# A change to a kernel

A Trainium2 kernel in raw Bass. Each change is traced through the code before it is run; then its result is given, and at the end why.

## The inputs

From the reference program:

~~~python
kernel_name = 'mk_hybrid_d1_jaxref_r4_a3fcd7'
~~~

The reference program's inputs, by name, type and shape:

~~~text
L0_attn_a_hidden_states: float32 [8, 512, 256]
L0_attn_a_Wq: float32 [256, 256]
L0_attn_a_bq: float32 [256]
L0_attn_a_Wk: float32 [256, 256]
L0_attn_a_bk: float32 [256]
L0_attn_a_Wv: float32 [256, 256]
L0_attn_a_bv: float32 [256]
L0_attn_a_Wo: float32 [256, 256]
L0_attn_a_bo: float32 [256]
L0_attn_b_conv_w: float32 [256, 1, 4]
L0_attn_b_conv_b: float32 [256]
L0_attn_b_x_proj_dt_w: float32 [64, 256]
L0_attn_b_dt_proj_w: float32 [256, 64]
L0_attn_b_dt_proj_b: float32 [256]
L0_attn_b_B_proj_w: float32 [16, 256]
L0_attn_b_C_proj_w: float32 [16, 256]
L0_attn_b_A_log: float32 [256, 16]
L0_attn_b_D_param: float32 [256]
L0_ffn_router_w: float32 [256, 8]
L0_ffn_w1: float32 [8, 256, 512]
L0_ffn_w3: float32 [8, 256, 512]
L0_ffn_w2: float32 [8, 512, 256]
~~~

## The kernel

This version passes the check below. Parts that the changes do not touch are left out, as marked.

~~~python
from contextlib import ExitStack
import concourse.bass as bass
from concourse import mybir
F32 = mybir.dt.float32
BF16 = mybir.dt.bfloat16
I32 = mybir.dt.int32
ALU = mybir.AluOpType
ACT = mybir.ActivationFunctionType
AX = mybir.AxisListType
P = 128
B, S, H = 8, 512, 256
NH, HD = 16, 16
T = B * S
NT = T // P
QT = S // P
HC = H // P
E, F = 8, 512
# ... lines 18 to 25 stand in the diff
MTILES = ROUTED // P + E - 1
MTILES += MTILES % 2
SPARE = MTILES - ROUTED // P
ROWS = E * CAP + SPARE * P
LB = 4
RB = 8
NS, RANK, TAPS = 16, 64, 4
BCR = 2 * NS
MASKED = -1e30
BIG = 3.0e38
LN_EXP = 'natural_log_exp_and_others'
MAGIC = 12582912.0
CF_ID, CF_TRI, CF_ONE = 0, P, 2 * P
CF_IOTA = 3 * P
CF_FRESH = CF_IOTA + QT * E
CF_REGION = CF_FRESH + QT * E
CF_PART = CF_REGION + E
CF_TB = CF_PART + 1
CF_N = CF_TB + MTILES * E
CB_ID, CB_MT, CB_MR, CB_SEL = 0, 128, 256, 384
CB_N = CB_SEL + BCR * P
def rows(v, n):
    return v.rearrange("(a n) -> a n", a=1).to_broadcast([P, n])
def build_attention(nc, sems, x, cf, cb, d, eps, way, rest, x_rest):
    ident = cf[:, CF_ID:CF_ID + P]
    ident_b = cb[:, CB_ID:CB_ID + P]
    mask_t = cb[:, CB_MT:CB_MT + P]
    mask_r = cb[:, CB_MR:CB_MR + P]
    KOFF = [0, 512, 896, 1152]
    PTW = 1280
    HG = 32
    with ExitStack() as ctx:
        def sb(name, shape, dt=F32):
            return ctx.enter_context(nc.sbuf_tensor(name, shape, dt))
        def ps(name, shape):
            return ctx.enter_context(nc.psum_tensor(name, shape, F32))
        used = []
        def sem(name):
            used.append(sems.enter_context(nc.semaphore(name)))
            return used[-1]
        wqkvo = sb("wqkvo", [P, 4, HC, H])
        qkbias = sb("qkbias", [P, 4])
        vbias = sb("vbias", [P, H])
        obias = sb("obias", [P, H])
        stats = sb("at_stats", [P, QT, 6])
        mv = sb("at_mv", [P, QT, 2])
        lnvar = sb("at_lnvar", [P, QT])
        rstd = sb("at_rstd", [P, QT])
        pause = sb("at_pause", [P, 1])
        xh = sb("at_xh", [P, QT, H])
        xT = sb("at_xT", [P, HC, S])
        qk32 = sb("qk32", [P, 4, S])
        parts = sb("parts", [P, SPLITS, 4, S], BF16)
        KS = [sb(f"KS{i}", [MROWS, NH, S], BF16) for i in range(2)]
        QS = [sb(f"QS{i}", [MROWS, NH, S], BF16) for i in range(2)]
        V = [sb(f"V{i}", [P, QT, NH, HG]) for i in range(2)]
        rowmax = sb("rowmax", [P, QT, NH])
        m32 = sb("m32", [NH, S])
        mparts = sb("mparts", [NH, SPLITS, S], BF16)
        probs = [sb(f"probs{i}", [P, PTW]) for i in range(4)]
        recip = sb("recip", [P, 2, QT, 4])
        oT = sb("oT", [P, S])
        attn = sb("attn", [P, QT, H])
        attnT = sb("attnT", [P, HC, S])
        scr = nc.dram_tensor("qk_parts", [2, SPLITS, 4, P, S], BF16).ap()
        sc = [ps(f"sc{i}", [P, 512]) for i in range(3)]
        mx = [ps(f"mx{i}", [P, 512]) for i in range(2)]
        O = ps("O", [P, 512])
        misc = [ps(f"misc{i}", [P, 512]) for i in range(2)]
        w_in = sem("w_in")
        ones_set = sem("ones_set")
        stat_done = sem("stat_done")
        var_ready = sem("var_ready")
        ln_done = sem("ln_done")
        rstd_ready = sem("rstd_ready")
        xh_ready = sem("xh_ready")
        xT_psum = sem("xT_psum")
        xT_ready = sem("xT_ready")
        qk_psum = sem("qk_psum")
        qk_evac = sem("qk_evac")
        qk_rest1 = sem("qk_rest1")
# ... lines 107 to 113 stand in the diff
        mx_read = sem("mx_read")
        mT_psum = sem("mT_psum")
        mT_evac = sem("mT_evac")
        m_rest1 = sem("m_rest1")
        m_part2 = sem("m_part2")
        m_part3 = sem("m_part3")
        m_stacked = sem("m_stacked")
        sc_psum = sem("sc_psum")
        exp_done = sem("exp_done")
        pv_done = sem("pv_done")
        oT_evac = sem("oT_evac")
        o_turned = sem("o_turned")
        recip_done = sem("recip_done")
        o_read = sem("o_read")
        aT_psum = sem("aT_psum")
        aT_evac = sem("aT_evac")
        wo_psum = sem("wo_psum")
        wo_sum = sem("wo_sum")
        wo_evac = sem("wo_evac")
        NW = 7
        way.begin(sems, ctx, [misc[1], misc[0]], misc[0], attnT)
        def schedule(eng, norm, project, values, maxima, attend):
            for b in range(2):
                norm(b)
                project(b, b)
                values(b, b)
            maxima(0, 0)
            attend(0, 0, True, True)
            with eng.Fori(0, (B - 4) // 2) as it:
                for par in range(2):
                    attend(2 * it + 1 + par, 1 - par, True, True)
            attend(B - 3, 1, True, True)
            attend(B - 2, 0, True, False)
            attend(B - 1, 1, False, False)
# ... lines 148 to 154 stand in the diff
                return range(0)
            a = (slot - FIRST_SLOT) * PER_SLOT
            return range(a, min(a + PER_SLOT, len(units)))
        block = ctx.enter_context(nc.Block())
        @block.sync
        def _(sp):
            for i, w in enumerate(("Wq", "Wk", "Wv", "Wo")):
                sp.dma_start(wqkvo[:, i], d[w].rearrange("(c p) n -> p c n", p=P)).then_inc(w_in, 16)
            sp.dma_start(qkbias[:, :], d["bqk"]).then_inc(w_in, 16)
            sp.dma_start(vbias[:, :], rows(d["bv"], H)).then_inc(w_in, 16)
            sp.dma_start(obias[:, :], rows(d["bo"], H)).then_inc(w_in, 16)
# ... lines 166 to 187 stand in the diff
                    sp.dma_start(QS[par][KROWS + s:KROWS + s + 1], mparts[:, s, :]).then_inc(m_stacked, 16)
            def norm(b):
                pass
            def project(b, par):
                store_parts(b, par)
                stack(b, par)
            def values(b, par):
                pass
            def attend(b, par, nxt, more):
                if nxt:
                    maxima(b + 1, 1 - par)
                if more:
                    store_parts(b + 2, par)
                    stack(b + 2, par)
            schedule(sp, norm, project, values, maxima, attend)
        @block.gpsimd
        def _(pool):
            def norm(b):
                pass
            def project(b, par):
                pass
            def values(b, par):
                pass
            def maxima(b, par):
                pool.wait_ge(mT_evac, b + 1)
                nc.gpsimd.tensor_tensor(m32[:, :], m32[:, :], mparts[:, 0, :], ALU.subtract).then_inc(m_rest1, 1)
                pool.wait_ge(m_part2, b + 1)
                nc.gpsimd.tensor_tensor(mparts[:, 2, :], m32[:, :], mparts[:, 1, :], ALU.subtract).then_inc(m_part3, 1)
            def attend(b, par, nxt, more):
                if not isinstance(b, int) or b >= 1:
                    way.scatter(pool, b - 1, 1 - par)
                if nxt:
                    maxima(b + 1, 1 - par)
            way.start_pool(pool)
            schedule(pool, norm, project, values, maxima, attend)
            way.scatter(pool, B - 1, (B - 1) % 2)
        @block.scalar
        def _(act):
            def norm(b):
                act.wait_ge(var_ready, b + 1)
                nc.scalar.activation(lnvar[:, :], mv[:, :, 1], ACT.Ln, bias=eps[:, 0:1]).then_inc(ln_done, 1)
                act.wait_ge(ln_done, b + 1)
                nc.scalar.activation(rstd[:, :], lnvar[:, :], ACT.Exp, scale=-0.5).then_inc(rstd_ready, 1)
            def turned(b):
                for c in range(HC):
                    act.wait_ge(xT_psum, HC * b + c + 1)
                    nc.scalar.copy(xT[:, c, :], misc[1 - c][:, :]).then_inc(xT_ready, 1)
            def queries_keys(b, js):
                if not isinstance(b, int) or b >= 1:
                    act.wait_ge(qk_part3, b)
                    act.wait_ge(parts_out, 16 * b)
                for j in js:
                    act.wait_ge(qk_psum, 4 * b + j + 1)
                    nc.scalar.activation(parts[:, 0, j, :], misc[1 - j % 2][:, :], ACT.Identity, bias=qkbias[:, j:j + 1])
                    nc.scalar.activation(qk32[:, j, :], misc[1 - j % 2][:, :], ACT.Identity, bias=qkbias[:, j:j + 1]).then_inc(qk_evac, 1)
            def project(b, par):
                turned(b)
                queries_keys(b, range(4))
            def values(b, par):
                pass
            def first_part(b):
                act.wait_ge(mT_psum, b + 1)
                if not isinstance(b, int) or b >= 1:
                    act.wait_ge(m_stacked, 16 * SPLITS * b)
                nc.scalar.mul(mparts[:, 0, :], misc[0][0:NH, :], -1.0)
                nc.scalar.mul(m32[:, :], misc[0][0:NH, :], -1.0).then_inc(mT_evac, 1)
            def second_part(b):
                act.wait_ge(m_rest1, b + 1)
                nc.scalar.copy(mparts[:, 1, :], m32[:, :]).then_inc(m_part2, 1)
            def maxima(b, par):
                first_part(b)
                second_part(b)
            def group_out(b, g):
                act.wait_ge(pv_done, NH * b + 4 * g + 4)
                if g or not isinstance(b, int) or b >= 1:
                    act.wait_ge(o_turned, NH // 4 * b + g)
                nc.scalar.copy(oT[:, :], O[:, :]).then_inc(oT_evac, 1)
            def attend(b, par, nxt, more):
                for h in range(NH):
                    if h >= 4 or not isinstance(b, int) or b >= 1:
                        act.wait_ge(pv_done, NH * b + h - 3)
                    for n, (c0, c1) in enumerate(((0, 512), (512, 896), (896, 1280))):
                        act.wait_ge(sc_psum, 3 * (NH * b + h) + n + 1)
                        nc.scalar.activation(probs[h % 4][:, c0:c1], sc[n][:, 0:c1 - c0], ACT.Exp,
                                             scale=HD ** -0.5).then_inc(exp_done, 1)
# ... lines 273 to 287 left out
                    if nxt and h == MAXIMA_SLOT:
                        first_part(b + 1)
                    if nxt and h == MAXIMA_SLOT + 1:
                        second_part(b + 1)
                group_out(b, NH // 4 - 1)
# ... lines 293 to 301 left out
        def _(dve):
# ... lines 303 to 321 left out
            def values(b, par):
                if not isinstance(b, int) or b >= 2:
                    dve.wait_ge(pv_done, NH * (b - 1))
                for n in range(2):
                    dve.wait_ge(v_psum, 2 * b + n + 1)
                    nc.vector.tensor_tensor(
                        V[par][:, 2 * n:2 * n + 2, :, 0:HD],
                        misc[1 - n][:, :].rearrange("p (i h e) -> p i h e", i=2, h=NH),
                        vbias[:, :].rearrange("p (a h e) -> p a h e", a=1, h=NH).to_broadcast([P, 2, NH, HD]),
                        ALU.add).then_inc(v_evac, 1)
            def unit(b, u):
                h, n, i = units[u]
                dve.wait_ge(mx_psum, len(units) * b + u + 1)
                nc.vector.tensor_reduce(rowmax[:, i, h:h + n], mx[u % 2][:, 0:n * (i + 1) * P].rearrange("p (h k) -> p h k", h=n),
                                        AX.X, ALU.max).then_inc(mx_read, 1)
            def split(b, step):
# ... lines 338 to 349 left out
            def project(b, par):
                for step in range(3):
                    split(b, step)
            def maxima(b, par):
                for u in range(len(units)):
                    unit(b, u)
            def group(b, g):
                o = misc[g % 2][:, :].rearrange("p (i h e) -> p i h e", i=QT, h=4)
                dve.wait_ge(o_turned, NH // 4 * b + g + 1)
                if g == 0 and (not isinstance(b, int) or b >= 1):
                    dve.wait_ge(aT_psum, HC * b)
                nc.vector.reciprocal(recip[:, g % 2], o[:, :, :, HD]).then_inc(recip_done, 1)
                dve.wait_ge(recip_done, NH // 4 * b + g + 1)
                a = attn[:, :, 64 * g:64 * g + 64].rearrange("p i (h e) -> p i h e", h=4)
                nc.vector.tensor_tensor(a, o[:, :, :, 0:HD],
                                        recip[:, g % 2].rearrange("p i (h a) -> p i h a", a=1).to_broadcast([P, QT, 4, HD]),
                                        ALU.mult).then_inc(o_read, 1)
            def attend(b, par, nxt, more):
                for h in range(NH):
                    if nxt:
# ... lines 370 to 375 left out
                    if more and h in SPLIT_SLOTS:
                        split(b + 2, SPLIT_SLOTS.index(h))
# ... lines 378 to 388 left out
                group(b, NH // 4 - 1)
                for n in range(2):
# ... lines 391 to 395 left out
                    nc.vector.tensor_tensor(
                        xb, xb, obias[:, :].rearrange("p (a e) -> p a e", a=1).to_broadcast([P, 2, H]),
                        ALU.add).then_inc(wo_sum, 1)
                if more:
                    values(b + 2, par)
            for i in range(2):
                nc.vector.memset(KS[i][KROWS:MROWS], 1.0).then_inc(ones_set, 1)
                nc.vector.memset(V[i][:, :, :, HD:HG], 0.0).then_inc(ones_set, 1)
                dve.wait_ge(ones_set, 3 * i + 2)
                nc.vector.memset(V[i][:, :, :, HD:HD + 1], 1.0).then_inc(ones_set, 1)
            dve.wait_ge(w_in, 16 * NW)
            way.start_dve(dve)
            schedule(dve, norm, project, values, maxima, attend)
            dve.wait_ge(wo_sum, 2 * B)
            way.stats(dve, B - 1)
            way.normalize(dve, B - 1, (B - 1) % 2)
            way.choose(dve, B - 1)
            way.place(dve, B - 1, (B - 1) % 2)
        @block.tensor
        def _(pe):
            def turn_tokens(b):
                pe.wait_ge(xh_ready, b + 1)
                if isinstance(b, int) and b < 2:
                    if b:
                        pe.wait_ge(v_evac, 2 * b)
                else:
                    pe.wait_ge(o_read, NH // 4 * (b - 2) + 2)
                for c in range(HC):
                    for i in range(QT):
                        last = nc.tensor.transpose(misc[1 - c][:, i * P:(i + 1) * P], xh[:, i, c * P:(c + 1) * P], ident)
                    last.then_inc(xT_psum, 1)
            def queries_keys(b, js):
                for j in js:
                    if j < 2:
                        pe.wait_ge(xT_ready, HC * b + 2)
                    else:
                        pe.wait_ge(qk_evac, 4 * b + j - 1)
                    for c in range(HC):
                        last = nc.tensor.matmul(misc[1 - j % 2][:, :], wqkvo[:, j // 2, c, (j % 2) * P:(j % 2 + 1) * P],
                                                xT[:, c, :], start=c == 0, stop=c == HC - 1)
                    last.then_inc(qk_psum, 1)
            def norm(b):
                pass
            def project(b, par):
                turn_tokens(b)
                queries_keys(b, range(4))
            def values(b, par):
                for n in range(2):
                    if isinstance(b, int) and b < 2:
                        pe.wait_ge(qk_evac, 4 * b + n + 3)
                    else:
                        pe.wait_ge(wo_evac, 2 * (b - 2) + n + 1)
                    for i in range(2):
                        for c in range(HC):
                            t = 2 * n + i
                            last = nc.tensor.matmul(misc[1 - n][:, i * H:(i + 1) * H], xT[:, c, t * P:(t + 1) * P],
                                                    wqkvo[:, 2, c, :], start=c == 0, stop=c == HC - 1)
                    last.then_inc(v_psum, 1)
            def unit(b, par, u):
                h0, n, i = units[u]
                if u >= 2 or not isinstance(b, int) or b >= 1:
                    pe.wait_ge(mx_read, len(units) * b + u - 1)
                w = (i + 1) * P
                for j in range(n):
                    nc.tensor.matmul(mx[u % 2][:, j * w:(j + 1) * w], QS[par][0:KROWS, h0 + j, i * P:w], KS[par][0:KROWS, h0 + j, 0:w],
                                     start=True, stop=False)
                    last = nc.tensor.matmul(mx[u % 2][:, j * w + i * P:(j + 1) * w], ident_b, mask_r, start=False, stop=True)
                last.then_inc(mx_psum, 1)
            def turn_maxima(b):
                pe.wait_ge(mx_read, len(units) * (b + 1))
                if isinstance(b, int) and b == 0:
                    pe.wait_ge(v_evac, 4)
                else:
                    pe.wait_ge(o_read, NH // 4 * b - 1)
                for i in range(QT):
# ... lines 471 to 478 stand in the diff
                for n, kts in enumerate(((0,), (1,), (2, 3))):
                    if n:
                        ahead(2)
                    if h >= 1 or not isinstance(b, int) or b >= 1:
                        pe.wait_ge(exp_done, 3 * (NH * b + h - 1) + n + 1)
                    at = 0
                    for kt in kts:
                        w = S - kt * P
                        nc.tensor.matmul(sc[n][:, at:at + w], KS[par][:, h, kt * P:(kt + 1) * P], QS[par][:, h, kt * P:S],
                                         start=True, stop=False)
                        last = nc.tensor.matmul(sc[n][:, at:at + P], ident_b, mask_t, start=False, stop=True)
                        at += w
                    last.then_inc(sc_psum, 1)
            def weigh(b, par, h0):
                pe.wait_ge(exp_done, 3 * (NH * b + h0 + 2))
                if h0 % 4 == 0 and (h0 or not isinstance(b, int) or b >= 1):
                    pe.wait_ge(oT_evac, NH // 4 * b + h0 // 4)
                for kt in range(QT):
                    for h in (h0, h0 + 1):
                        r = slice(HG * (h % 4), HG * (h % 4) + HG)
                        last = nc.tensor.matmul(O[r, kt * P:S], V[par][:, kt, h, :],
                                                probs[h % 4][:, KOFF[kt]:KOFF[kt] + S - kt * P],
                                                start=kt == 0, stop=kt == QT - 1, skip_group_check=True)
                last.then_inc(pv_done, 2)
            def turn_heads(b, g, more):
                pe.wait_ge(oT_evac, NH // 4 * b + g + 1)
                if g == 0:
                    if isinstance(b, int) and b == 0:
                        pe.wait_ge(v_evac, 4)
                    else:
                        pe.wait_ge(way.placed, b)
                elif g >= 2:
                    pe.wait_ge(o_read, NH // 4 * b + g - 1)
                    if more:
                        pe.wait_ge(qk_evac, 4 * (b + 2) + 4)
                for i in range(QT):
                    last = nc.tensor.transpose(misc[g % 2][:, i * P:(i + 1) * P], oT[:, i * P:(i + 1) * P], ident)
                last.then_inc(o_turned, 1)
# ... lines 517 to 527 stand in the diff
                    ahead(2)
                    if h and h % 2 == 0:
                        weigh(b, par, h - 2)
                    ahead(8)
                    if more and h == XT_SLOT:
                        turn_tokens(b + 2)
                    if more and h == Q_SLOT:
                        queries_keys(b + 2, range(2))
                    if more and h == K_SLOT:
                        queries_keys(b + 2, range(2, 4))
                    if not isinstance(b, int) or b >= 1:
                        if h == 1:
                            if nxt:
                                pe.wait_ge(v_evac, 2 * (b + 2))
                            else:
                                pe.wait_ge(wo_evac, 2 * b)
                            way.turn(pe, b - 1, 1 - par)
                        if h == 2:
                            way.logits(pe, b - 1)
                        if h == 4:
                            way.count(pe, b - 1)
                    if h % 4 == 1 and h > 1:
                        turn_heads(b, h // 4 - 1, more)
                    if nxt and h == MAXIMA_SLOT:
                        turn_maxima(b + 1)
                weigh(b, par, NH - 2)
                turn_heads(b, NH // 4 - 1, more)
                pe.wait_ge(o_read, NH // 4 * (b + 1))
                if nxt:
                    pe.wait_ge(mT_evac, b + 2)
                for c in range(HC):
                    for i in range(QT):
                        last = nc.tensor.transpose(misc[1 - c][:, i * P:(i + 1) * P], attn[:, i, c * P:(c + 1) * P], ident)
                    last.then_inc(aT_psum, 1)
                pe.wait_ge(aT_evac, HC * (b + 1))
                for n in range(2):
                    for i in range(2):
                        for c in range(HC):
                            t = 2 * n + i
                            last = nc.tensor.matmul(misc[1 - n][:, i * H:(i + 1) * H], attnT[:, c, t * P:(t + 1) * P],
                                                    wqkvo[:, 3, c, :], start=c == 0, stop=c == HC - 1)
                    last.then_inc(wo_psum, 1)
                if more:
                    values(b + 2, par)
            pe.wait_ge(w_in, 16 * NW)
            pe.wait_ge(ones_set, 6)
            pe.wait_ge(way.router_in, 16)
            schedule(pe, norm, project, values, maxima, attend)
            pe.wait_ge(wo_evac, 2 * B)
            way.turn(pe, B - 1, (B - 1) % 2)
            way.logits(pe, B - 1)
            way.count(pe, B - 1)
    return used + way.used
def normalize_on_act(nc, act, to, x, b, mv, rstd, minus, shift, step, count):
    nc.scalar.activation(minus[:, :], rstd[:, :], ACT.Identity, scale=-1.0).then_inc(step, 1)
    act.wait_ge(step, 2 * count + 1)
    for i in range(QT):
        last = nc.scalar.activation(shift[:, i:i + 1], mv[:, i, 0:1], ACT.Identity, scale=minus[:, i:i + 1])
    last.then_inc(step, 1)
    act.wait_ge(step, 2 * count + 2)
    for i in range(QT):
        last = nc.scalar.activation(to[:, i, :], x[:, QT * b + i, :], ACT.Identity, scale=rstd[:, i:i + 1],
                                    bias=shift[:, i:i + 1])
    return last
class Router:
    CHOOSE, PLACE = 12, 9
    def __init__(self, nc, keep_sems, keep, tag, x, cf, eps, zero, xs, scattered):
        def sb(name, shape, dt=F32):
            return keep.enter_context(nc.sbuf_tensor(f"{tag}_{name}", shape, dt))
        self.tag, self.zero, self.scattered = tag, zero, scattered
        self.router = sb("router", [P, HC, E])
        self.slots = [sb(f"slots{c}", [P, NT], I32) for c in range(2)]
        self.weights = [sb(f"weights{c}", [P, NT]) for c in range(2)]
        self.tile_expert = sb("tile_expert", [P, MTILES], I32)
# ... lines 602 to 605 left out
        self.router_in, self.step_end, self.pads_ready, self.pads_in, self.gap_ready, self.ratio_ready = (
            keep_sems.enter_context(nc.semaphore(f"{tag}_{name}"))
# ... lines 608 to 615 left out
        self.part = cf[:, CF_PART:CF_PART + 1]
        self.tiles = cf[:, CF_TB:CF_TB + MTILES * E].rearrange("p (t e) -> p t e", e=E)
    def begin(self, sems, ctx, turn_banks, logit_bank, xT=None):
        nc = self.nc
        def sb(name, shape, dt=F32):
            return ctx.enter_context(nc.sbuf_tensor(f"{self.tag}_{name}", shape, dt))
        def sem(name):
            self.used.append(sems.enter_context(nc.semaphore(f"{self.tag}_{name}")))
            return self.used[-1]
        self.used = []
# ... lines 626 to 633 left out
        self.xh = [sb(f"xh{i}", [P, QT, H]) for i in range(2)]
        self.xT = sb("xT", [P, HC, S]) if xT is None else xT
# ... lines 636 to 662 left out
    def end(self, ctx):
        nc = self.nc
        def sb(name, shape, dt=F32):
            return ctx.enter_context(nc.sbuf_tensor(f"{self.tag}_{name}", shape, dt))
# ... lines 667 to 701 left out
    def choose(self, dve, r):
# ... lines 703 to 708 left out
        def over_e(a):
            return a.rearrange("p (t a) -> p t a", a=1).to_broadcast([P, QT, E])
# ... lines 711 to 725 left out
    def place(self, dve, r, par):
# ... lines 727 to 737 left out
        then(nc.vector.tensor_tensor(self.run[:, :, :], self.run[:, :, :],
                                     self.free[:, :].rearrange("p (e a) -> p e a", a=1).to_broadcast([P, E, QT]), ALU.add))
# ... lines 740 to 752 left out
    def finish_dve(self, dve):
# ... lines 754 to 760 left out
        then(nc.vector.tensor_tensor(self.padf[:, :], self.free[:, :], self.part.to_broadcast([P, E]), ALU.add))
# ... lines 762 to 767 left out
        then(nc.vector.tensor_tensor(self.tcmp[:, :, :], self.tiles,
                                     self.ends[:, :].rearrange("p (a e) -> p a e", a=1).to_broadcast([P, MTILES, E]), ALU.is_ge))
# ... lines 770 to 773 left out
        then(nc.vector.tensor_tensor(self.cmp[:, :, :, :], self.slotr[:, :, :].rearrange("p c (t a) -> p c t a", a=1).to_broadcast(shape),
                                     self.region[:, 1:E].rearrange("p (a b e) -> p a b e", a=1, b=1).to_broadcast(shape), ALU.is_ge))
        then(nc.vector.tensor_tensor(self.cmp[:, :, :, :], self.cmp[:, :, :, :],
                                     self.delta[:, 0:E - 1].rearrange("p (a b e) -> p a b e", a=1, b=1).to_broadcast(shape), ALU.mult))
# ... lines 778 to 782 left out
        then(nc.vector.tensor_tensor(self.tcmp[:, :, :], self.tcmp[:, :, :],
                                     self.delta[:, :].rearrange("p (a e) -> p a e", a=1).to_broadcast([P, MTILES, E]), ALU.mult))
# ... lines 785 to 827 left out
    def _tick(self, n):
        return self.nc.gpsimd.tensor_tensor(self.tick[:, n:n + 1], self.part, self.part, ALU.mult)
# ... lines 830 to 849 left out
def build_experts(nc, sems, tag, cf, weights, weights_in, w_in, xs, ys, tile_expert, tile_row, stored):
    ident = cf[:, CF_ID:CF_ID + P]
    w1, w3, w2 = weights
    with ExitStack() as ctx:
        def sb(name, shape, dt=F32):
            return ctx.enter_context(nc.sbuf_tensor(f"{tag}_{name}", shape, dt))
        def ps(name, shape):
            return ctx.enter_context(nc.psum_tensor(f"{tag}_{name}", shape, F32))
        def sem(name):
            return sems.enter_context(nc.semaphore(f"{tag}_{name}"))
        xin = sb("xin", [P, LB, H])
# ... lines 861 to 864 left out
        yo = sb("yo", [P, LB, H])
# ... lines 866 to 887 left out
        def _(sp):
            for e in range(1, E):
                sp.wait_ge(w_in, 48 * e)
                for w, w_dram in zip(weights, weights_in):
                    sp.dma_start(w[:, e], w_dram[e].rearrange("(c p) f -> p c f", p=P)).then_inc(w_in, 16)
        @block.gpsimd
        def _(pool):
# ... lines 895 to 909 left out
        def _(act):
# ... lines 911 to 928 left out
        def _(dve):
            def put_out(it, t, par, n):
                dve.wait_ge(out_done, t + 1)
                nc.vector.tensor_copy(yo[:, n, :], out_p[par][:, 0:H]).then_inc(y_ready, 1)
# ... lines 933 to 955 left out
        def _(pe):
# ... lines 957 to 985 left out
            def down(t, par):
# ... lines 987 to 990 left out
                for c in range(FC):
                    last = nc.tensor.matmul(out_p[par][:, 0:H], hT[par][:, c, :], w2[:, e, c, :], start=c == 0, stop=c == FC - 1)
# ... lines 993 to 1013 left out
class Gather:
    def __init__(self, nc, sems, ctx, tag, x, ys, way, fetched):
        self.nc, self.x, self.ys, self.way, self.fetched = nc, x, ys, way, fetched
        self.got = ctx.enter_context(nc.sbuf_tensor(f"{tag}_got", [P, RB, 2, H], F32))
        self.first = sems.enter_context(nc.semaphore(f"{tag}_first"))
# ... lines 1019 to 1030 left out
    def add(self, dve, tiles):
        for t in tiles:
            dve.wait_ge(self.fetched[t % RB], 32 * (t // RB + 1))
            self.nc.vector.scalar_tensor_tensor(out=self.x[:, t, :], in0=self.got[:, t % RB, 0, :],
                                                scalar=self.way.weights[0][:, t:t + 1], in1=self.x[:, t, :],
                                                op0=ALU.mult, op1=ALU.add).then_inc(self.first, 1)
        for t in tiles:
            dve.wait_ge(self.first, t + 1)
# ... lines 1039 to 1041 left out
def build_combine(nc, sems, tag, x, ys, way, fetched, out):
    with ExitStack() as ctx:
        gather = Gather(nc, sems, ctx, tag, x, ys, way, fetched)
        written = sems.enter_context(nc.semaphore(f"{tag}_written"))
        block = ctx.enter_context(nc.Block())
        @block.gpsimd
        def _(pool):
            gather.fetch(pool, range(NT))
        @block.vector
        def _(dve):
# ... lines 1052 to 1054 left out
        def _(sp):
            for t in range(0, NT, 2):
                sp.wait_ge(gather.added, t + 2)
                sp.dma_start(out[:, t:t + 2, :], x[:, t:t + 2, :]).then_inc(written, 16)
            sp.wait_ge(written, 16 * (NT // 2))
def build_mamba(nc, sems, x, cf, cb_in, d, eps, ys, way1, fetched, way2):
    ident = cf[:, CF_ID:CF_ID + P]
    AHEAD = 4
    ones = cf[:, CF_ONE:CF_ONE + 1].rearrange("p (a t) -> p a t", a=1).to_broadcast([P, HC, S])
    with ExitStack() as ctx:
        def sb(name, shape, dt=F32):
            return ctx.enter_context(nc.sbuf_tensor(f"ma_{name}", shape, dt))
        def ps(name, shape):
            return ctx.enter_context(nc.psum_tensor(f"ma_{name}", shape, F32))
        def sem(name):
            return sems.enter_context(nc.semaphore(f"ma_{name}"))
# ... lines 1071 to 1073 left out
        wdt2 = sb("wdt2", [RANK, H])
# ... lines 1075 to 1087 left out
        xh = sb("xh", [P, QT, H])
        xp = sb("xp", [P, HC, TAPS - 1 + S])
        xc = [sb(f"xc{i}", [P, HC, S]) for i in range(2)]
        low = sb("low", [RANK, S])
        mag = sb("mag", [P, HC, S])
        ez = sb("ez", [P, HC, S])
        up = sb("up", [P, HC, S])
        pos = sb("pos", [P, HC, S])
        dt = [sb(f"dt{i}", [P, HC, S]) for i in range(2)]
        dtx = [sb(f"dtx{i}", [P, HC, S]) for i in range(2)]
        bc32 = sb("bc32", [SPLITS * BCR, S])
        bcs = [sb(f"bcs{i}", [SPLITS * BCR, S], BF16) for i in range(2)]
        dA = [sb(f"dA{i}", [P, HC, S]) for i in range(AHEAD)]
        dBx = [sb(f"dBx{i}", [P, HC, S]) for i in range(2)]
        hs = [sb(f"hs{i}", [P, HC, S]) for i in range(2)]
        hC = [sb(f"hC{i}", [P, HC, S]) for i in range(2)]
        yT = sb("yT", [P, HC, S])
# ... lines 1105 to 1164 left out
        def between(n, b, par, nxt, more, norm, prepare):
            if nxt and n in prepare:
# ... lines 1167 to 1171 left out
        def _(sp):
# ... lines 1173 to 1183 left out
        def _(pool):
# ... lines 1185 to 1198 left out
            def split(b, par):
# ... lines 1200 to 1202 left out
                r = slice(2 * BCR, 3 * BCR)
                nc.gpsimd.tensor_tensor(bcs[par][r], bc32[r], bcs[par][r], ALU.subtract).then_inc(bc_ready, 1)
                pool.wait_ge(bc_ready, b + 1)
            prepare = {0: split, 1: soft}
            def states(b, par, nxt, more):
                for n in range(2):
                    between(n, b, par, nxt, more, {}, prepare)
# ... lines 1210 to 1220 left out
        def _(act):
# ... lines 1222 to 1274 left out
            def states(b, par, nxt, more):
                act.wait_ge(dt_ready, b + 1)
                for n in range(NS):
# ... lines 1278 to 1283 left out
                    between(n, b, par, nxt, more, norm, prepare)
# ... lines 1285 to 1296 left out
        def _(dve):
# ... lines 1298 to 1323 left out
            def both(bank):
                return bank[:, :].rearrange("p (a t) -> p a t", a=1).to_broadcast([P, HC, S])
# ... lines 1326 to 1338 left out
            def read(b, par, n):
# ... lines 1340 to 1348 left out
            def states(b, par, nxt, more):
                for n in range(NS):
                    if n < NS - 1:
                        drive(b, par, n + 1)
                    read(b, par, n)
                    if n < NS - 1:
                        scan(b, par, n + 1)
                    between(n, b, par, nxt, more, norm, {})
# ... lines 1357 to 1370 left out
                if nxt:
# ... lines 1372 to 1379 left out
                if nxt:
# ... lines 1381 to 1392 left out
        def _(pe):
# ... lines 1394 to 1403 left out
            def conv(c):
                def step(b, par):
                    pe.wait_ge(xp_ready, HC * (b + 1))
                    for k in range(TAPS):
                        last = nc.tensor.matmul(pp[c][:, :], taps[:, c, k, :], xp[:, c, k:k + S], start=k == 0, stop=k == TAPS - 1)
# ... lines 1409 to 1446 left out
            def states(b, par, nxt, more):
                for n in range(NS):
                    if n < NS - 2:
                        spread_b(b, par, n + 2)
                    elif nxt:
# ... lines 1452 to 1454 left out
                    elif nxt:
                        spread_c(b + 1, 1 - par, 0)
                    between(n, b, par, nxt, more, {}, prepare)
                    add_up(b, par, n)
                    if not isinstance(b, int) or b >= 1:
                        if n == 12:
                            if nxt:
# ... lines 1462 to 1490 left out
def build_ffn(nc, sems, tag, cf, weights_in, xs, ys, way, stored):
    with ExitStack() as ctx:
        def sb(name, shape):
            return ctx.enter_context(nc.sbuf_tensor(f"{tag}_{name}", shape, F32))
        w1 = sb("w1", [P, E, HC, F])
        w3 = sb("w3", [P, E, HC, F])
        w2 = sb("w2", [P, E, FC, H])
        w_in = sems.enter_context(nc.semaphore(f"{tag}_w_in"))
        way.end(ctx)
        with nc.Block() as block:
            @block.vector
            def _(dve):
                way.finish_dve(dve)
            @block.scalar
            def _(act):
# ... lines 1506 to 1508 left out
            def _(sp):
                for w, w_dram in zip((w1, w3, w2), weights_in[1:]):
# ... lines 1511 to 1513 left out
def build_layers(nc, hidden, cf_in, cb_in, attention_in, mamba_in, ffn_in, out):
# ... lines 1515 to 1517 left out
    xs = nc.dram_tensor("expert_rows_in", [ROWS, H], F32).ap()
    ys = nc.dram_tensor("expert_rows_out", [MTILES * P, H], F32).ap()
    with ExitStack() as sems, ExitStack() as ctx:
        x = ctx.enter_context(nc.sbuf_tensor("x", [P, NT, H], F32))
        cf = ctx.enter_context(nc.sbuf_tensor("cf", [P, CF_N], F32))
        cb = ctx.enter_context(nc.sbuf_tensor("cb", [P, CB_SEL], BF16))
        eps = ctx.enter_context(nc.sbuf_tensor("eps", [P, 1], F32))
        zero = ctx.enter_context(nc.sbuf_tensor("zero", [P, 1, H], F32))
        x_rest = sems.enter_context(nc.semaphore("x_rest"))
        x_loaded = sems.enter_context(nc.semaphore("x_loaded"))
        zeroed = sems.enter_context(nc.semaphore("zeroed"))
        cleared = sems.enter_context(nc.semaphore("cleared"))
        pool_dmas = [(sems.enter_context(nc.semaphore(f"scattered_{tag}")),
                      [sems.enter_context(nc.semaphore(f"stored_{tag}_{i}")) for i in range(LB)],
                      [sems.enter_context(nc.semaphore(f"fetched_{tag}_{i}")) for i in range(RB)]) for tag in ("f1", "f2")]
        with nc.Block() as block:
            @block.sync
            def _(sp):
                sp.dma_start(cf[:, :], cf_in).then_inc(x_loaded, 16)
                sp.dma_start(x[:, 0:QT, :], x_in[:, 0:QT, :]).then_inc(x_loaded, 16)
                sp.dma_start(cb[:, 0:CB_SEL], cb_in[:, 0:CB_SEL]).then_inc(x_loaded, 16)
                sp.wait_ge(zeroed, 1)
                sp.dma_start(xs[E * CAP:ROWS].rearrange(token_major, p=P),
                             zero[:, :, :].to_broadcast([P, SPARE, H])).then_inc(cleared, 16)
                sp.wait_ge(x_loaded, 48)
            @block.vector
            def _(dve):
                nc.vector.memset(eps[:, :], EPS)
                nc.vector.memset(zero[:, :, :], 0.0).then_inc(zeroed, 1)
        def router(keep, tag, pool_dmas):
            return Router(nc, sems, keep, tag, x, cf, eps, zero, xs, pool_dmas[0])
        with ExitStack() as keep1, ExitStack() as keep2:
            way1 = router(keep1, "f1", pool_dmas[0])
            way2 = router(keep2, "f2", pool_dmas[1])
            with nc.Block() as block:
                @block.sync
                def _(sp):
                    for way in (way1, way2):
                        sp.dma_start(way.router[:, :, :], ffn_in[0].rearrange("(c p) e -> p c e", p=P)).then_inc(way.router_in, 16)
                    sp.wait_ge(cleared, 16)
            with ExitStack() as attention_sems:
                rest = [(x[:, QT:2 * QT, :], x_in[:, QT:2 * QT, :]), (x[:, 2 * QT:, :], x_in[:, 2 * QT:, :])]
                used = build_attention(nc, attention_sems, x, cf, cb, attention_in, eps, way1, rest, x_rest)
                with nc.Block() as block:
                    @block.gpsimd
                    def _(pool):
                        for s in used:
                            pool.sem_clear(s)
            build_ffn(nc, sems, "f1", cf, ffn_in, xs, ys, way1, pool_dmas[0][1])
            build_mamba(nc, sems, x, cf, cb_in, mamba_in, eps, ys, way1, pool_dmas[0][2], way2)
            build_ffn(nc, sems, "f2", cf, ffn_in, xs, ys, way2, pool_dmas[1][1])
            build_combine(nc, sems, "f2", x, ys, way2, pool_dmas[1][2], x_out)
def _tables(np, bf16):
    i = np.arange(P)
    cf = np.zeros((P, CF_N), np.float32)
    cf[:, CF_ID:CF_ID + P] = np.eye(P)
    cf[:, CF_TRI:CF_TRI + P] = i[:, None] < i[None, :]
    cf[:, CF_ONE:CF_ONE + P] = 1
    cf[:, CF_IOTA:CF_IOTA + QT * E] = np.tile(np.arange(E) - E, QT)
    cf[:, CF_FRESH:CF_FRESH + QT * E] = np.tile(np.arange(QT) > 0, E)
    cf[:, CF_REGION:CF_REGION + E] = np.arange(E) * CAP
    cf[:, CF_PART] = i
    cf[:, CF_TB:CF_TB + MTILES * E] = np.repeat(np.arange(MTILES) * P, E)
    cb = np.zeros((P, CB_N), bf16)
    cb[:, CB_ID:CB_ID + P] = np.eye(P)
    cb[:, CB_MT:CB_MT + P] = np.where(i[:, None] > i[None, :], MASKED, 0)
    cb[:, CB_MR:CB_MR + P] = np.where(i[None, :] > i[:, None], MASKED, 0)
    for r in range(BCR):
        for s in range(SPLITS):
            cb[s * BCR + r, CB_SEL + r * P:CB_SEL + (r + 1) * P] = 1
    return cf, cb
def kernel(**inputs):
    import ml_dtypes as _ml
    import numpy as _np
    import concourse.bacc as _bacc
    from concourse import mybir as _mybir
    from concourse.bass_utils import run_bass_kernel_spmd as _run
    a = {k: _np.asarray(v) for k, v in inputs.items()}
    def by_half(v):
        return v.reshape(HC, P).T
    at = {k: a["L0_attn_a_" + k] for k in ("Wq", "bq", "Wk", "bk", "Wv", "bv", "Wo", "bo")}
# ... lines 1599 to 1606 stand in the diff
        "BC_proj_w": _np.concatenate([ma["B_proj_w"], ma["C_proj_w"]] * SPLITS, 0).T,
        "A_log": ma["A_log"], "D_param": by_half(ma["D_param"]),
    }
    ffn = {k: a["L0_ffn_" + k] for k in ("router_w", "w1", "w3", "w2")}
    nc = _bacc.Bacc("TRN2", target_bir_lowering=False, num_devices=1)
    arrays = {}
    def dram(name, v):
        v = _np.ascontiguousarray(v)
        arrays[f"in_{name}_dram"] = v
        return nc.dram_tensor(f"in_{name}_dram", v.shape, _mybir.dt.from_np(v.dtype), kind="ExternalInput").ap()
    hidden_in = dram("hidden", a["L0_attn_a_hidden_states"])
    cf_in, cb_in = dram("cf", cf), dram("cb", cb)
    attention_in = {k: dram(k, v) for k, v in attention.items()}
    mamba_in = {k: dram(k, v) for k, v in mamba.items()}
    ffn_in = [dram(k, v) for k, v in ffn.items()]
    out = nc.dram_tensor("out_0_dram", (B, S, H), _mybir.dt.from_np(_np.dtype("float32")), kind="ExternalOutput").ap()
    build_layers(nc, hidden_in, cf_in, cb_in, attention_in, mamba_in, ffn_in, out)
    r = _run(nc, [arrays], core_ids=[0])
    return r.results[0]["out_0_dram"]
~~~

## The check

Each version is built for the chip and then run in the instruction-level simulator with its race detector on. The run must end, and the outputs must be finite and agree with the reference within bounds. A version can fail by a data race, a semaphore race, a deadlock, NaN or inf, wrong values, a read of memory that it has not written, or a refusal by the build. The simulator fills memory that was never written with NaN and refuses most reads of bytes that still belong to an earlier tile. The race detector takes semaphore waits and drains, with what follows from them, as order. Queue order serves between TensorE's matmuls and transposes, except in the row-tile case below; on another engine it does not order a compute instruction's write after an earlier compute instruction's read, whatever the distance. It also counts as data races, when nothing orders them, two engines on one PSUM bank and 32-partition quadrant, reads included; two matmuls from different row tiles of one tiling mode into one bank and quadrant; and two Pool instructions in which different Q7 cores both read or both write the same 16 partitions, the cores being counted from each operand's start partition. A wait on an engine's compute instruction covers its earlier compute instructions. Most reads of SBUF or PSUM bytes last written under another tensor's name are refused, padding included.

## Change 1, to the kernel above

~~~diff
--- before.py
+++ after.py
@@ -18,8 +18,8 @@
 FC = F // P
 EPS = 1e-5
 SPLITS = 3
-PAIRS = ((0, 0), (0, 1), (1, 0), (1, 1), (0, 2), (2, 0))
-KROWS = len(PAIRS) * HD
+QRUNS, KRUNS = ((0, 3), (0, 2), (0, 1)), (0, 1, 2)
+KROWS = sum(n for _, n in QRUNS) * HD
 MROWS = KROWS + SPLITS
 ROUTED = 2 * T
 CAP = T + P
@@ -107,7 +107,7 @@
         qk_part2 = sem("qk_part2")
         qk_part3 = sem("qk_part3")
         parts_out = sem("parts_out")
-        stacked = sem("stacked")
+        stacked = [[sem(f"stacked{i}{m}") for m in range(2)] for i in range(2)]
         v_psum = sem("v_psum")
         v_evac = sem("v_evac")
         mx_psum = sem("mx_psum")
@@ -148,7 +148,10 @@
         SPLIT_SLOTS = (13, 14, 15)
         NORM_SLOT, XT_SLOT, Q_SLOT, K_SLOT = 5, 10, 11, 12
         units = [(h + j, n, i) for h in range(0, NH, 4) for i, n in enumerate((4, 2, 1, 1)) for j in range(0, 4, n)]
+        HALF_UNITS = (0, len(units) // 2)
         FIRST_SLOT, PER_SLOT = 5, 5
+        def stack_count(b, par):
+            return 16 * len(QRUNS) * (b - par + 2)
         MAXIMA_SLOT = 14
         def unit_range(slot):
             if slot < FIRST_SLOT:
@@ -166,22 +169,29 @@
             for to, source in rest:
                 sp.dma_start(to, source).then_inc(x_rest, 16)
             def store_parts(b, par):
-                split, read = b + 1, 16 * 12 * (b - 1)
+                split, read = b + 1, stack_count(b - 2, par)
                 sp.compute_val(read)
                 sp.wait_ge(qk_part3, split)
                 if not isinstance(b, int) or b >= 2:
-                    sp.wait_ge(stacked, read)
+                    sp.wait_ge(stacked[par][0], read)
+                    sp.wait_ge(stacked[par][1], read)
                 sp.dma_start(scr[par].rearrange("s j p t -> p s j t"), parts[:, :, :, :]).then_inc(parts_out, 16)
             def stack(b, par):
-                written, used = 16 * (b + 1), NH * (b - 1)
-                sp.compute_val(used)
+                written = 16 * (b + 1)
+                sp.compute_val(written)
                 sp.wait_ge(parts_out, written)
-                if not isinstance(b, int) or b >= 2:
-                    sp.wait_ge(pv_done, used)
-                for n, (kp, qp) in enumerate(PAIRS):
-                    r = slice(HD * n, HD * n + HD)
-                    sp.dma_start(QS[par][r], scr[par, qp, 0:2].rearrange("m (g e) t -> e (m g) t", e=HD)).then_inc(stacked, 16)
-                    sp.dma_start(KS[par][r], scr[par, kp, 2:4].rearrange("m (g e) t -> e (m g) t", e=HD)).then_inc(stacked, 16)
+                for m in range(2):
+                    if not isinstance(b, int) or b >= 2:
+                        sp.wait_ge(sc_psum, 3 * (NH * (b - 2) + 8 * (m + 1)))
+                    heads = slice(8 * m, 8 * m + 8)
+                    r = 0
+                    for (first, n), part in zip(QRUNS, KRUNS):
+                        q = scr[par, first:first + n, m].rearrange("s (e g) t -> s e (g t)", e=HD)
+                        k = scr[par, part:part + 1, 2 + m].rearrange("s (e g) t -> s e (g t)", e=HD)
+                        sp.dma_start(QS[par][r:r + n * HD, heads].rearrange("r g t -> r (g t)"), q).then_inc(stacked[par][m], 16)
+                        sp.dma_start(KS[par][r:r + n * HD, heads].rearrange("r g t -> r (g t)"),
+                                     k.to_broadcast([n, HD, 8 * S])).then_inc(stacked[par][m], 16)
+                        r += n * HD
             def maxima(b, par):
                 sp.wait_ge(m_part3, b + 1)
                 for s in range(SPLITS):
@@ -471,8 +481,9 @@
                     last = nc.tensor.transpose(misc[0][0:NH, i * P:(i + 1) * P], rowmax[:, i, :], ident)
                 last.then_inc(mT_psum, 1)
             def maxima(b, par):
-                pe.wait_ge(stacked, 16 * 12 * (b + 1))
                 for u in range(len(units)):
+                    if u in HALF_UNITS:
+                        pe.wait_ge(stacked[par][HALF_UNITS.index(u)], stack_count(b, par))
                     unit(b, par, u)
                 turn_maxima(b)
             def scores(b, par, h, ahead):
@@ -517,11 +528,11 @@
             def attend(b, par, nxt, more):
                 pe.wait_ge(m_stacked, 16 * SPLITS * (b + 1))
                 for h in range(NH):
-                    if nxt and h == FIRST_SLOT:
-                        pe.wait_ge(stacked, 16 * 12 * (b + 2))
                     todo = list(unit_range(h)) if nxt else []
                     def ahead(n):
                         for u in todo[:n]:
+                            if u in HALF_UNITS:
+                                pe.wait_ge(stacked[1 - par][HALF_UNITS.index(u)], stack_count(b + 1, 1 - par))
                             unit(b + 1, 1 - par, u)
                         del todo[:n]
                     scores(b, par, h, ahead)
@@ -1599,8 +1610,9 @@
     ma = {k: a["L0_attn_b_" + k] for k in ("conv_w", "conv_b", "x_proj_dt_w", "dt_proj_w", "dt_proj_b",
                                            "B_proj_w", "C_proj_w", "A_log", "D_param")}
     cf, cb = _tables(_np, _ml.bfloat16)
-    attention = {k: at[k].T for k in ("Wq", "Wk", "Wv", "Wo")}
-    attention.update(bqk=_np.concatenate([at["bq"], at["bk"]]).reshape(2 * HC, P).T, bv=at["bv"], bo=at["bo"])
+    by_dim = _np.arange(H).reshape(HC, NH // HC, HD).transpose(0, 2, 1).reshape(H)
+    attention = {"Wq": at["Wq"].T[:, by_dim], "Wk": at["Wk"].T[:, by_dim], "Wv": at["Wv"].T, "Wo": at["Wo"].T}
+    attention.update(bqk=_np.concatenate([at["bq"][by_dim], at["bk"][by_dim]]).reshape(2 * HC, P).T, bv=at["bv"], bo=at["bo"])
     mamba = {
         "conv_w": ma["conv_w"][:, 0], "conv_b": by_half(ma["conv_b"]), "x_proj_dt_w": ma["x_proj_dt_w"].T,
         "dt_proj_w": ma["dt_proj_w"].T, "dt_proj_b": by_half(ma["dt_proj_b"]),
~~~

### Trace

1. The diff in order.
 - Constants: `PAIRS` becomes `QRUNS`/`KRUNS`; `KROWS` is recomputed.
 - Semaphores: `stacked` becomes four, indexed `[par][m]`.
 - New `HALF_UNITS` and `stack_count`.
 - `store_parts`: its wait moves to both halves of `stacked[par]`.
 - `stack`: 12 DMAs become 6 per half of the heads. The wait on `pv_done` becomes one on `sc_psum`. Sources and destinations of `scr`, `QS`, `KS` are reshaped, and K is broadcast.
 - PE `maxima` and `attend`: the `stacked` wait moves in front of units 0 and len/2.
 - Host: `Wq`, `Wk`, `bqk` columns are permuted by `by_dim`.

2. Constants. `KROWS = (3+2+1)*16 = 96`, as 6*16 was, and `MROWS` stays 99. The ones memset `KS[i][KROWS:MROWS]` still starts at partition 96, beside the DMA rows 0..95. No space grows.

3. Are the six products the same? Run (0,3) with K part 0 fills rows 0..47 with Q parts 0,1,2 against K part 0. Run (0,2) with K part 1 fills rows 48..79 with Q 0,1. Run (0,1) with K part 2 fills rows 80..95 with Q 0. As (k,q) that gives (0,0),(0,1),(0,2),(1,0),(1,1),(2,0), the old set in another order. The contraction sums over rows, so only fp32 rounding order moves.

4. Is the permutation matched by the view? `by_dim` reshapes 256 to [2,8,16] and transposes to [2,16,8], so new column 128c+8e+g holds head 8c+g, dim e. The projection puts column half j%2 on partitions, so partition p=8e+g. The stack reads `"s (e g) t -> s e (g t)"` with e=16: dim e, then head g of the half. `heads = slice(8*m, 8*m+8)` receives head 8m+g. Q is `scr[par, .., m]`, K is `scr[par, .., 2+m]`, matching j=0,1 for Q and 2,3 for K. The bias concatenation is permuted half by half likewise. V and Wo stay in the old order, and `V[par]` is still read with `h e`. Consistent.

5. Are the DMA patterns legal? Q source: s stride 4*128*512, e stride 8*512, (g t) stride 1 count 4096, since g steps 512 and t has 512 values. Destination: `QS[par][r:r+n*HD, heads]` has 8 adjacent heads, so "r (g t)" is 4096 contiguous bf16 at offset 0 or 4096 of the row, inside 16*512=8192. Element counts for n=3: 48*4096 = 3*16*4096, in the same order (part, then e, then run). K: [1,16,4096] broadcast to [n,16,4096] repeats a source. The Trainium skill's DMA page allows a source to repeat, while a destination must name each element once, which this one does. The destination steps partitions only through dim 0, as that page demands.

6. Does the rank mismatch, [48,4096] against [3,16,4096], break the build? The untouched line `sp.dma_start(QS[par][KROWS + s:KROWS + s + 1], mparts[:, s, :])` pairs [1,16,512] with [16,512], so unequal ranks pass there, though by a unit dim only. How the builder treats a split 48 = 3*16 is not printed. Nothing printed refuses it; a small risk stays open.

7. Counts. Each half of one batch issues 3 Q + 3 K DMAs = 96 on `stacked[par][m]`. `stack_count(b,par) = 48*(b-par+2)`.
 - b=0,par=0: 96.
 - b=1,par=1: 96.
 - b=2,par=0: 192.
 - b=7,par=1: 384 = 4*96, for batches 1,3,5,7.
 - Loop body it=0: `attend(1,1)` asks for batch 2 at `1-par`=0, 192. `attend(2,0)` asks for batch 3 at par 1, 48*4=192.
 All agree, and every wait is for the full total so far, so no partial DMA count can satisfy it.

8. Is each unit covered by its half? Each group of four heads gives 1+2+4+4 = 11 units, 44 in all, so `HALF_UNITS = (0, 22)`. Unit 22 is the first with h=8; units 0..21 read heads 0..7. In `attend`, `unit_range(5)` begins at 0 and `unit_range(9)` is 20..24, so both waits occur once inside `ahead`, before their unit. The last range, slot 13, is 40..43. The deleted wait at `FIRST_SLOT` guarded only units, since nothing of batch b+1's `QS` is read earlier. The scores of batch b+1 follow all units on PE.

9. Does the new `sc_psum` wait protect the old data? `stack(b)` for b>=2 overwrites heads 8m..8m+7 of batch b-2. It waits for `3*(NH*(b-2)+8*(m+1))`: for b=2, 24 and then 48. `scores` raises 3 per head, so 24 means heads 0..7 are finished, with the mask matmul as the last incrementing one. 48 means all 16. `weigh` reads `V` and `probs`, neither `QS` nor `KS`, so dropping `pv_done` exposes nothing here. Units of batch b-2 precede its scores on PE and are covered by the same wait. For b=7, m=0: 3*(80+8)=264, which is batch 5, head 7.

10. Did the row 96..98 writes lean on `pv_done`? SP's `maxima(b+1)` writes `QS[1-par]` rows 96..98, last read by scores of batch b-1. It waits `m_part3 >= b+2`, which descends from `mT_psum` at PE slot 14 of `attend(b)`, after every score of b-1. Closed without `pv_done`.

11. `scr` and `parts`. `store_parts(b)` waits both halves at `stack_count(b-2,par)` = 48*(b-par): 96 for b=2, 96 for b=3. All 12 reads of `scr[par]` by batch b-2 have then landed. `stack(b)` still waits `parts_out >= 16*(b+1)` before reading. `compute_val(written)` only replaces the precomputed value.

12. Semaphore race? New increments on `stacked[par][m]` for b+2 come after SP's wait on `sc_psum` of batch b. PE reached those scores only past its own waits for batch b on both halves. SP also waited both in `store_parts`. So no wait can be met by a later batch's increments. All four pass through `sem()`, hence enter `used` and are cleared in the later block.

13. Deadlock? SP in `attend(b)` needs `m_part3`, then `qk_part3 >= b+3` (the DVE split in slots 13..15), then `sc_psum` of head 15 of batch b. Does PE need this stack before head 15 of batch b? It waits there for batch b+1's stack, issued one attend earlier, and ACT's `parts_out >= 16*(b+2)` concerns batch b+1 as well. No cycle. In the prologue b is 0 or 1 and no `sc_psum` wait is issued; PE's `maxima(0,0)` waits 96 on each half, which SP supplies.

14. Weighing. The riskiest new access is the early overwrite of heads 0..7 in `QS[par]`/`KS[par]` while heads 8..15 may still be read. It is closed by `sp.wait_ge(sc_psum, 3 * (NH * (b - 2) + 8 * (m + 1)))`. The layout closes against `by_dim`. What stays open is the builder's treatment of the unequal DMA ranks, with no printed line against it. The forecast is a pass.

Verdict before the run: it passes the check (chance of passing: 85 in 100).

### Result

The version passed the check.

## Why change 1 passed

A near version failed with a semaphore race:

~~~text
SemaphoreRace: SP (I-123) increments semaphore 157:stacked0 from 96 to 112 and is not ordered after PE (I-3749)'s wait for it >= 96, which can be met by SP (I-108) (incremented it to 16), SP (I-109) (incremented it to 32), SP (I-110) (incremented it to 48), SP (I-111) (incremented it to 64), SP (I-112) (incremented it to 80), SP (I-113) (incremented it to 96) and also by SP (I-109) (incremented it to 32), SP (I-110) (incremented it to 48), SP (I-111) (incremented it to 64), SP (I-112) (incremented it to 80), SP (I-113) (incremented it to 96) and this update: on hardware the wait may pass after either.
~~~

From that version to this one (the hunks that bear on the fault; 2 others are left out):

~~~diff
--- before.py
+++ after.py
@@ -108,5 +108,5 @@
         qk_part3 = sem("qk_part3")
         parts_out = sem("parts_out")
-        stacked = [sem(f"stacked{m}") for m in range(2)]
+        stacked = [[sem(f"stacked{i}{m}") for m in range(2)] for i in range(2)]
         v_psum = sem("v_psum")
         v_evac = sem("v_evac")
@@ -151,4 +151,6 @@
         HALF_UNITS = (0, len(units) // 2)
         FIRST_SLOT, PER_SLOT = 5, 5
+        def stack_count(b, par):
+            return 16 * len(QRUNS) * (b - par + 2)
         MAXIMA_SLOT = 14
         def unit_range(slot):
@@ -187,7 +189,7 @@
                         q = scr[par, first:first + n, m].rearrange("s (e g) t -> s e (g t)", e=HD)
                         k = scr[par, part:part + 1, 2 + m].rearrange("s (e g) t -> s e (g t)", e=HD)
-                        sp.dma_start(QS[par][r:r + n * HD, heads].rearrange("r g t -> r (g t)"), q).then_inc(stacked[m], 16)
+                        sp.dma_start(QS[par][r:r + n * HD, heads].rearrange("r g t -> r (g t)"), q).then_inc(stacked[par][m], 16)
                         sp.dma_start(KS[par][r:r + n * HD, heads].rearrange("r g t -> r (g t)"),
-                                     k.to_broadcast([n, HD, 8 * S])).then_inc(stacked[m], 16)
+                                     k.to_broadcast([n, HD, 8 * S])).then_inc(stacked[par][m], 16)
                         r += n * HD
             def maxima(b, par):
@@ -482,5 +484,5 @@
                 for u in range(len(units)):
                     if u in HALF_UNITS:
-                        pe.wait_ge(stacked[HALF_UNITS.index(u)], 16 * 2 * len(QRUNS) * (b + 1))
+                        pe.wait_ge(stacked[par][HALF_UNITS.index(u)], stack_count(b, par))
                     unit(b, par, u)
                 turn_maxima(b)
~~~

The easiest place to break is the prologue. `norm(b)`, `project(b, b)` and `values(b, b)` run for both batches before `maxima(0, 0)`. SP's `stack` has no `sc_psum` wait for b = 0 or 1, and SP waits for no `stacked` count there either; in the near version, by the message, batch 1's increments are not ordered after batch 0's.

The near version counted both batches on `stacked[m]`. I-108 to I-113 are batch 0's six DMAs of the first half, 6*16 = 96. I-123 raises `stacked0` from 96 to 112 and is likely batch 1's first. PE's wait for 96 can be met by I-109 to I-113 plus I-123, with I-108 still landing.

`stacked = [[sem(f"stacked{i}{m}") for m in range(2)] for i in range(2)]` sends batch 1 to `stacked[1]`, so only batch 0's six can bring `stacked[0][0]` to 96. `stack_count` counts each parity alone: 96, 96, 192, up to 384.

The next user of `stacked[0][m]`, batch 2, is issued after `sp.wait_ge(sc_psum, 3 * (NH * (b - 2) + 8 * (m + 1)))`, 24 or 48. PE reaches those scores only past its batch 0 waits.

The message states the race. The Trainium skill's DMA page gives the same hazard: two DMAs in flight on one semaphore can fill each other's count. Why the older single `stacked` passed is not shown by any run.

On a chip. No chip run of this version is shown, and a pass in the simulator leaves that open.

The trace in hindsight. The forecast was right. Step 12 decided it: increments for b+2 follow SP's `sc_psum` wait, and PE is by then past its own waits for b. Step 7's "every wait is for the full total so far" is true but insufficient: the near version's wait for 96 was also a full total, and it failed. Step 12 argues only b against b+2. It never treats batches 0 and 1 in the prologue, the very case the near run exposes; the parity index in its argument covers it silently. Step 6 left open whether the builder takes [48,4096] against [3,16,4096]; the result settles that it builds. Step 13 ties `qk_part3` to the DVE's `split`, whose body is left out.

To carry over. When a change splits or re-indexes a DMA completion semaphore, find the places, prologue included, where a second batch's DMAs are issued before the first batch's wait has passed. Check that the two batches count on different semaphores or that a wait orders them.
